# A change to a kernel

A Trainium2 kernel in raw Bass. Each change is traced through the code before it is run; then its result is given, and at the end why.

## The inputs

The reference program's inputs, by name, type and shape:

~~~text
L0_attn_a_hidden_states: float32 [16, 1024, 256]
L0_attn_a_Wq: float32 [256, 256]
L0_attn_a_Wk: float32 [256, 256]
L0_attn_a_Wv: float32 [256, 256]
L0_attn_a_Wb: float32 [256, 4]
L0_attn_a_conv_q_w: float32 [256, 4]
L0_attn_a_conv_k_w: float32 [256, 4]
L0_attn_a_conv_v_w: float32 [256, 4]
L0_attn_a_local_w: float32 [256, 7]
L0_attn_a_mid_w: float32 [256, 25]
L0_attn_a_r_w1: float32 [312, 624]
L0_attn_a_r_b1: float32 [624]
L0_attn_a_r_w2: float32 [624, 16]
L0_attn_a_r_b2: float32 [16]
L0_attn_a_mix_w: float32 [4, 64]
L0_attn_a_onorm_w: float32 [64]
L0_attn_a_Wo: float32 [256, 256]
L0_attn_b_w_qkv: float32 [768, 256]
L0_attn_b_w_out: float32 [256, 256]
L0_ffn_slot_init: float32 [64, 256]
L0_ffn_slot_scale: float32 [64, 1]
L0_ffn_w1: float32 [128, 512]
L0_ffn_b1: float32 [128]
L0_ffn_w2: float32 [64, 128]
L0_ffn_b2: float32 [64]
L0_ffn_gru_wih: float32 [768, 256]
L0_ffn_gru_whh: float32 [768, 256]
L0_ffn_gru_bih: float32 [768]
L0_ffn_gru_bhh: float32 [768]
L0_ffn_wv: float32 [256, 256]
L0_ffn_bv: float32 [256]
L0_ffn_wo: float32 [256, 256]
L0_ffn_bo: float32 [256]
L0_ffn_tau: float32 [1]
~~~

## The kernel

This version passes the check below. Parts that the changes do not touch are left out, as marked.

~~~python
from collections import namedtuple
from contextlib import ExitStack
import numpy as np
import concourse.bass as bass
from concourse import mybir
ALU = mybir.AluOpType
ACT = mybir.ActivationFunctionType
AX = mybir.AxisListType
F32 = mybir.dt.float32
BF16 = mybir.dt.bfloat16
P = 128
SEQS, L, D = 16, 1024, 256
T = L // P
HALVES = D // P
BANK = 512
NB = L // BANK
H, DH = 4, 64
# ... lines 18 to 20 left out
MID_STEPS, LOCAL_STEPS = -(-MID // SHIFTS), -(-LOCAL // SHIFTS)
PAD = SHIFTS * (MID_STEPS - 1)
PATHS = 4
FEATS = 14 * H
HID = 2 * (D + FEATS)
HC = -(-HID // P)
HLAST = HID - (HC - 1) * P
# ... lines 28 to 34 left out
CHUNK = 32
BLOCKS = P // CHUNK
def chain_of(eng, sem):
    count = [0]
    def settle(ins):
        count[0] += 1
        ins.then_inc(sem, 1)
        eng.wait_ge(sem, count[0])
    return settle
def bc(ap, n):
    return ap.unsqueeze(len(ap.shape)).to_broadcast(list(ap.shape) + [n])
# ... lines 46 to 49 left out
def clear(nc, s):
    nums = [x.num for x in s]
    nc.sync.sem_clear(range(min(nums), max(nums) + 1))
    nc.all_engine_barrier()
def setup(nc, w, k, ps, s):
    with ExitStack() as tmp:
        def sb(name, shape, dt=F32):
            return tmp.enter_context(nc.sbuf_tensor(name, shape, dt))
# ... lines 58 to 119 left out
            def _(pool):
                nc.gpsimd.memset(mean64[:], 1.0 / SLOTS).then_inc(s.const, 1)
                nc.gpsimd.memset(k.mhalf[:], -0.5).then_inc(s.const, 1)
                nc.gpsimd.memset(k.xn[:, :, D:D + 1], 1.0).then_inc(s.const, 1)
# ... lines 124 to 189 left out
def layer_norm(nc, k, ps, s, x, load=None):
    with nc.Block() as block:
        if load is not None:
            @block.sync
            def _(sp):
                sp.dma_start(x[:], load).then_inc(s.x_in, 16)
        @block.vector
        def _(dve):
# ... lines 198 to 206 left out
            nc.vector.tensor_scalar(k.vare[:], k.mv[:, :, 1], EPS, None, ALU.add).then_inc(s.var, 1)
# ... lines 208 to 215 left out
        def _(pool):
            pool.wait_ge(s.var, 1)
            nc.gpsimd.tensor_tensor(k.rstd[:], k.vare[:], k.mhalf[:, 0:T], ALU.pow).then_inc(s.rstd, 1)
        @block.tensor
        def _(pe):
            for n in range(NB):
                for a in range(HALVES):
                    for i in range(BANK // P):
                        t = n * (BANK // P) + i
                        pe.wait_ge(s.xn, t + 1)
                        last = nc.tensor.transpose(ps[:, HALVES * n + a, i * P:(i + 1) * P],
                                                   k.xn[:, t, a * P:(a + 1) * P], k.ident[:])
                    last.then_inc(s.turned, 1)
        @block.scalar
        def _(act):
            for n in range(NB):
                act.wait_ge(s.turned, HALVES * n + 1)
                nc.scalar.activation(k.xnT[:, 0, n * BANK:(n + 1) * BANK], ps[:, HALVES * n, :], ACT.Copy)
    clear(nc, s)
def project_and_convolve(nc, k, m, rep, pre, vT, acc, ps, s):
    outs = [vT, m.kT, m.qT]
    sq = [x[:].rearrange("p t d -> p (t d)").rearrange("p (a l) -> p a l", a=HALVES) for x in (m.local_tm, m.mid_tm)]
    with nc.Block() as block:
        @block.gpsimd
        def _(pool):
            nc.gpsimd.memset(pre[:, :, :, 0:3], 0.0).then_inc(s.padded, 1)
            pool.wait_ge(s.padded, 1)
            nc.gpsimd.memset(rep[:, :, 0:PAD + SHIFTS - 1], 0.0).then_inc(s.padded, 1)
        @block.sync
        def _(sp):
            sp.wait_ge(s.padded, 2)
            sp.wait_ge(s.silu, HALVES)
            for sh in range(SHIFTS):
                for g in range(P // CG):
                    sp.dma_start(rep[CG * sh:CG * (sh + 1), g::P // CG, PAD + sh:PAD + L],
                                 vT[CG * g:CG * (g + 1), :, 0:L - sh]).then_inc(s.rep, 16)
            sp.wait_ge(s.rep, 16 * SHIFTS * (P // CG))
        @block.tensor
        def _(pe):
# ... lines 255 to 265 left out
            for t in range(T):
                for c in range(HALVES):
                    last = nc.tensor.matmul(ps[:, 4, t * H:(t + 1) * H], k.xnT[:, c, t * P:(t + 1) * P],
                                            k.wb[:, c, :], start=(t == 0 and c == 0), stop=(c == HALVES - 1),
                                            skip_group_check=True)
# ... lines 271 to 292 left out
        def _(act):
            def evacuate(i):
                for a in range(HALVES):
                    for n in range(NB):
# ... lines 297 to 300 left out
                        nc.scalar.activation(pre[:, i % 2, a, 3 + n * BANK:3 + (n + 1) * BANK], ps[:, u % 4, :],
                                             ACT.Copy).then_inc(s.pre, 1)
# ... lines 303 to 316 left out
            for u in range(T // 2):
                act.wait_ge(s.turned, u + 1)
                nc.scalar.activation(m.v_tm[:, 2 * u:2 * u + 2, :].rearrange("p t d -> p (t d)"), ps[:, u, :],
                                     ACT.Copy).then_inc(s.tm, 1)
# ... lines 321 to 355 left out
def long_convolutions(nc, k, m, rep, A, TT, bounce, ps, s):
    Xd = m.delta_tm
# ... lines 358 to 366 left out
    def rows(b):
# ... lines 368 to 370 left out
    with nc.Block() as block:
        @block.gpsimd
        def _(pool):
            nc.gpsimd.memset(X, 0.0).then_inc(s.zeroed, 1)
            pool.wait_ge(s.zeroed, 1)
            nc.gpsimd.memset(X.rearrange("p i j -> p (i j)")[:, 0:CHUNK * CHUNK:CHUNK + 1], 1.0).then_inc(s.zeroed, 1)
            pool.wait_ge(s.zeroed, 2)
            nc.gpsimd.memset(TT, 0.0).then_inc(s.zeroed, 1)
            pool.wait_ge(s.zeroed, 3)
            nc.gpsimd.memset(Xd[:], 0.0).then_inc(s.zeroed, 1)
            nc.gpsimd.tensor_tensor(m.rn[:], m.ss[:], k.mhalf[:].rearrange("p (i n) -> p i n", i=2),
                                    ALU.pow).then_inc(s.rnorm, 1)
        @block.sync
        def _(sp):
            sp.wait_ge(s.a, T)
            for b in range(BLOCKS):
                sp.dma_start(bounce[0, b].rearrange("g r c -> r g c"),
                             heads(A, P)[rows(b), :, rows(b)]).then_inc(s.blocks_out, 16)
# ... lines 389 to 395 left out
            sp.wait_ge(s.zeroed, 4)
# ... lines 397 to 405 left out
        def _(pe):
            for u in range(T // 2):
                if u >= 2:
                    pe.wait_ge(s.a, 2 * (u - 1))
                for j in range(2):
                    t = 2 * u + j
                    for h in range(H):
                        part = slice(DH * (h % 2), DH * (h % 2) + DH)
# ... lines 414 to 418 left out
            for u, (c, a, n) in enumerate(units):
                steps, base = ((MID_STEPS, 0), (LOCAL_STEPS, MID_STEPS))[c]
# ... lines 421 to 445 left out
        def _(act):
            for c, dst in enumerate((m.mid_tm, m.local_tm)):
                for u in range(4 * c, 4 * c + 4):
                    a, n = units[u][1:]
                    act.wait_ge(s.conv, u + 1)
                    nc.scalar.activation(out_cm(a, n * BANK, BANK), ps[:, u % 4, :].rearrange("p (r d) -> p r d", d=D),
                                         ACT.Copy).then_inc(s.evac, 1)
                if c:
                    act.wait_ge(s.inverse_out, 32)
                for v in range(T // 2):
                    act.wait_ge(s.turned, c * (T // 2) + v + 1)
                    nc.scalar.activation(dst[:, 2 * v:2 * v + 2, :].rearrange("p t d -> p (t d)"),
                                         ps[:, 4 + v, :], ACT.Copy).then_inc(s.tm, 1)
        @block.vector
        def _(dve):
            settle = chain_of(dve, s.dve)
            settle(nc.vector.reciprocal(m.negd[:], m.ss[:, 0, :]))
            settle(nc.vector.tensor_tensor(m.negd[:], m.negd[:], m.beta[:], ALU.mult))
            settle(nc.vector.tensor_scalar(m.negd[:], m.negd[:], -1.0, None, ALU.mult))
            for u in range(T // 2):
                dve.wait_ge(s.gram, u + 1)
                for odd in range(2):
                    nc.vector.tensor_tensor(
                        heads(A, P)[:, 2 * u * H + odd:(2 * u + 2) * H:2],
                        ps[:, 4 + 2 * (u % 2) + odd, :].rearrange("p (g n) -> p g n", n=P),
                        bc(m.negd[:, 2 * u * H + odd:(2 * u + 2) * H:2], P), ALU.mult).then_inc(s.a, 1)
            dve.wait_ge(s.zeroed, 2)
            dve.wait_ge(s.blocks, 16)
            for i in range(1, CHUNK):
                settle(nc.vector.tensor_tensor(product[:, 0:i, 0:i], block_a[:, i:i + 1, 0:i].to_broadcast([P, i, i]),
                                               X[:, 0:i, 0:i].rearrange("p j c -> p c j"), ALU.mult))
                last = nc.vector.tensor_reduce(X[:, i, 0:i], product[:, 0:i, 0:i], AX.X, ALU.add)
                if i < CHUNK - 1:
                    settle(last)
                else:
                    last.then_inc(s.inverse, 1)
            dve.wait_ge(s.inverse, 1)
            nc.vector.tensor_copy(XT, X.rearrange("p i j -> p j i")).then_inc(s.inverse, 1)
            dve.wait_ge(s.rnorm, 1)
            settle(nc.vector.tensor_tensor(m.e[:], m.rn[:, 0, :], m.beta[:], ALU.mult))
# ... lines 486 to 694 stand in the diff
        def sb(name, shape):
            return tmp.enter_context(nc.sbuf_tensor(name, shape, F32))
        cross = sb("ro_cross", [P, 2, T, D])
        square = sb("ro_square", [P, 1, T, D])
        F = sb("ro_f", [P, T, FEATS])
        var = sb("ro_var", [P, T, PATHS * H])
        FT = sb("ro_ft", [FEATS, L])
        h1T = sb("ro_h1", [P, HC, L])
        lg = sb("ro_lg", [P, T * H, PATHS])
        red = sb("ro_red", [P, T * H])
        paths = [m.local_tm, m.mid_tm, m.delta_tm, m.v_tm]
# ... lines 706 to 710 left out
        with nc.Block() as block:
            @block.gpsimd
            def _(pool):
                for n, (i, j) in enumerate(pairs):
                    if n >= 2:
                        pool.wait_ge(s.crossed, n - 1)
                    nc.gpsimd.tensor_tensor(cross[:, n % 2], paths[i][:], paths[j][:], ALU.mult).then_inc(s.cross, 1)
            @block.scalar
            def _(act):
# ... lines 720 to 724 left out
                for n in range(NB):
                    act.wait_ge(s.ft_ps, n + 1)
                    nc.scalar.activation(FT[:, n * BANK:(n + 1) * BANK], ps[0:FEATS, n, :], ACT.Copy).then_inc(s.ft, 1)
                for n in range(NB):
                    for c in range(HC):
                        u = n * HC + c
                        rows = P if c < HC - 1 else HLAST
                        act.wait_ge(s.h1_ps, u + 1)
                        nc.scalar.activation(h1T[0:rows, c, n * BANK:(n + 1) * BANK], ps[0:rows, 2 + u % 4, :], ACT.Silu,
                                             bias=k.rb1[0:rows, c:c + 1]).then_inc(s.h1, 1)
# ... lines 735 to 738 left out
            def _(dve):
# ... lines 740 to 768 left out
                nc.vector.tensor_tensor(lg[:], lg[:], bc(red[:], PATHS), ALU.subtract).then_inc(s.shifted, 1)
# ... lines 770 to 775 left out
            def _(pe):
# ... lines 777 to 781 left out
                for n in range(NB):
                    for c in range(HC):
                        u = n * HC + c
                        rows = P if c < HC - 1 else HLAST
# ... lines 786 to 796 left out
                for t in range(T):
                    for c in range(HC):
                        rows = P if c < HC - 1 else HLAST
                        last = nc.tensor.matmul(ps[:, 6, t * H * PATHS:(t + 1) * H * PATHS], h1T[0:rows, c, t * P:(t + 1) * P],
                                                k.rw2[0:rows, c, :], start=(t == 0 and c == 0), stop=(c == HC - 1),
                                                skip_group_check=True)
                last.then_inc(s.logits, 1)
    clear(nc, s)
def mix_and_project(nc, k, m, ps, s):
    with ExitStack() as tmp:
        def sb(name, shape):
            return tmp.enter_context(nc.sbuf_tensor(name, shape, F32))
        part = [sb(f"mi_part{i}", [P, T, D]) for i in range(PATHS)]
# ... lines 810 to 820 left out
        with nc.Block() as block:
            @block.gpsimd
            def _(pool):
                nc.gpsimd.tensor_tensor(by_head(part[2]), by_head(paths[2]), weight(2), ALU.mult).then_inc(s.part, 1)
                pool.wait_ge(s.mixed, 1)
                nc.gpsimd.tensor_tensor(weighted[:], mixed[:], k.mixw[:].unsqueeze(1).to_broadcast([P, T, D]),
                                        ALU.mult).then_inc(s.weighted, 1)
                pool.wait_ge(s.scale_in, 1)
                nc.gpsimd.tensor_tensor(ms[:, 3, :], ms[:, 2, :], k.mhalf[:, 0:T * H], ALU.pow).then_inc(s.scale, 1)
            @block.vector
            def _(dve):
# ... lines 832 to 837 left out
                dve.wait_ge(s.part, 1)
                nc.vector.tensor_tensor(mixed[:], part[0][:], part[2][:], ALU.add).then_inc(s.mixed, 1)
# ... lines 840 to 850 left out
                for u in range(T // 2):
                    rows = slice(2 * u * H, (2 * u + 2) * H)
# ... lines 853 to 862 left out
            def _(act):
                act.wait_ge(s.mixed, 1)
                nc.scalar.activation(flat(sq), flat(mixed), ACT.Square).then_inc(s.square, 1)
                act.wait_ge(s.weighted, 1)
                act.wait_ge(s.sq_free, 1)
                nc.scalar.activation(flat(sq), flat(weighted), ACT.Square).then_inc(s.square, 1)
                for n in range(NB):
                    act.wait_ge(s.turned, HALVES * n + 1)
                    nc.scalar.activation(oT[:, 0, n * BANK:(n + 1) * BANK], ps[:, HALVES * n, :], ACT.Copy).then_inc(s.ot0, 1)
            @block.tensor
            def _(pe):
# ... lines 874 to 881 left out
                for t in range(T):
# ... lines 883 to 885 left out
                    for a in range(HALVES):
                        last = nc.tensor.matmul(ps[:, 4 + t // 2, (t % 2) * D:(t % 2 + 1) * D], oT[:, a, t * P:(t + 1) * P],
                                                k.wo[:, a, :], start=(t % 2 == 0 and a == 0), stop=(a == HALVES - 1),
                                                skip_group_check=True)
# ... lines 890 to 892 left out
def slot_ffn(nc, k, ps, s, tag, store=None):
    with ExitStack() as tmp:
        def sb(name, shape):
            return tmp.enter_context(nc.sbuf_tensor(name, shape, F32))
# ... lines 897 to 911 left out
        with nc.Block() as block:
            @block.tensor
            def _(pe):
# ... lines 915 to 929 left out
                for n in range(NB):
# ... lines 931 to 933 left out
                    last.then_inc(s.at_ps, 1)
# ... lines 935 to 966 left out
            def _(act):
                for n in range(NB):
                    act.wait_ge(s.h_ps, n + 1)
                    nc.scalar.activation(hT[:, n * BANK:(n + 1) * BANK], ps[:, n, :], ACT.Gelu,
                                         bias=k.hbias[:, 0:1]).then_inc(s.h, 1)
                act.wait_ge(s.shifted, 1)
                nc.scalar.activation(alpha[:].rearrange("p t n -> p (t n)"), alpha[:].rearrange("p t n -> p (t n)"),
                                     ACT.Exp).then_inc(s.exp, 1)
                for n in range(NB):
                    act.wait_ge(s.at_ps, n + 1)
                    nc.scalar.activation(alphaT[:, n * BANK:(n + 1) * BANK], ps[0:SLOTS, 4 + n, :],
                                         ACT.Copy).then_inc(s.alphat, 1)
                act.wait_ge(s.rz_in, 1)
                nc.scalar.activation(rz[:], rz[:], ACT.Tanh, scale=0.5).then_inc(s.rz, 1)
                act.wait_ge(s.n_in, 1)
                nc.scalar.activation(new[:], new[:], ACT.Tanh).then_inc(s.n, 1)
            @block.vector
            def _(dve):
# ... lines 985 to 1025 left out
                for u in range(T // 2):
                    dve.wait_ge(s.out, u + 1)
                    xs = k.x1[:, 2 * u:2 * u + 2, :].rearrange("p t d -> p (t d)")
                    nc.vector.tensor_tensor(xs, xs, ps[:, u, :], ALU.add).then_inc(s.x_out, 1)
            if store is not None:
                @block.sync
                def _(sp):
                    sp.wait_ge(s.x_out, T // 2)
                    sp.dma_start(store, k.x1[:]).then_inc(s.stored, 16)
                    sp.wait_ge(s.stored, 16)
    clear(nc, s)
GH = 4
AG = AH // GH
NBUF = 3
# ... lines 1040 to 1046 left out
def softmax_attention(nc, k, ps, s, stacked):
    with ExitStack() as tmp:
        def sb(name, shape, dt=F32):
            return tmp.enter_context(nc.sbuf_tensor(name, shape, dt))
        qs = sb("sa_qs", [P, NBUF, GH, L], BF16)
        ks = sb("sa_ks", [P, NBUF, GH, L], BF16)
# ... lines 1053 to 1059 left out
        with ExitStack() as early:
# ... lines 1061 to 1073 left out
            def max_pe(pe, g, first, n):
# ... lines 1075 to 1079 left out
                for t, j, c in PIECES[first:first + n]:
                    bank = take(pe)
# ... lines 1082 to 1090 left out
            def max_dve(dve, g, first, n):
                for t, j, c in PIECES[first:first + n]:
                    bank = give(dve)
# ... lines 1094 to 1096 left out
            def turn_max_pe(pe, g):
                pe.wait_ge(s.nm, g + 1)
                for n in range(NB):
                    bank = take(pe)
# ... lines 1101 to 1104 left out
            def turn_max_dve(dve, settle, g):
# ... lines 1106 to 1111 left out
                for n in range(NB):
                    bank = give(dve)
# ... lines 1114 to 1140 left out
            def sums_pe(pe, g, st):
                n, kt = STEPS[st]
                off = max(0, kt * P - n * BANK)
                if kt == 0 and g * NB + n:
                    pe.wait_ge(s.o_out, g * NB + n)
# ... lines 1146 to 1152 left out
            def turn_sums_pe(pe, g, n):
                pe.wait_ge(s.o_out, g * NB + n + 1)
                bank = take(pe)
# ... lines 1156 to 1158 left out
            def sums_dve(dve, g, n):
                dve.wait_ge(s.sums, g * len(STEPS) + (n + 1) * (BANK // P) + n * (BANK // P))
                nc.vector.tensor_copy(osb[:], ps[:, 7, :]).then_inc(s.o_out, 1)
            def turn_sums_dve(dve, settle, g, n):
                bank = give(dve).rearrange("p (i j c) -> p i j c", i=BANK // P, j=GH)
# ... lines 1164 to 1170 left out
            with nc.Block() as block:
                @block.gpsimd
                def _(pool):
                    nc.gpsimd.memset(va[:, :, :, AD:AD + 1], 1.0).then_inc(s.const, 1)
                    pool.wait_ge(s.const, 1)
                    nc.gpsimd.memset(ks[NCOMB * AD:QROWS], 1.0).then_inc(s.const, 1)
                    pool.wait_ge(s.const, 2)
                    for u in range(2 * HALVES * NB):
                        i, a, n = u // (HALVES * NB), u // NB % HALVES, u % NB
                        cols = slice(n * BANK, (n + 1) * BANK)
                        pool.wait_ge(s.second, u + 1)
                        nc.gpsimd.tensor_tensor(parts[i][:, 2, a, cols], rest[:, u % 2, :], parts[i][:, 1, a, cols],
                                                ALU.subtract).then_inc(s.third, 1)
                @block.tensor
                def _(pe):
# ... lines 1186 to 1194 left out
                    for t in range(T):
                        for c in range(HALVES):
                            last = nc.tensor.matmul(ps[:, 4 + t // 2, (t % 2) * D:(t % 2 + 1) * D],
                                                    k.xnT[:, c, t * P:(t + 1) * P], k.wqkvT[:, c, 2 * D:3 * D],
                                                    start=(t % 2 == 0 and c == 0), stop=(c == HALVES - 1),
                                                    skip_group_check=True)
# ... lines 1201 to 1220 left out
                def _(act):
                    for u in range(2 * HALVES * NB):
# ... lines 1223 to 1225 left out
                        nc.scalar.activation(parts[i][:, 0, a, cols], ps[:, u % 4, :], ACT.Copy).then_inc(s.first, 1)
                        act.wait_ge(s.rest, u + 1)
                        nc.scalar.activation(parts[i][:, 1, a, cols], rest[:, u % 2, :], ACT.Copy).then_inc(s.second, 1)
                    for u in range(T // 2):
                        act.wait_ge(s.v_ps, u + 1)
                        nc.scalar.activation(va[:, 2 * u:2 * u + 2, :, 0:AD],
                                             ps[:, 4 + u, :].rearrange("p (t h d) -> p t h d", t=2, h=AH),
                                             ACT.Copy).then_inc(s.v_out, 1)
# ... lines 1234 to 1245 left out
                def _(dve):
                    settle = chain_of(dve, s.dve)
                    for u in range(2 * HALVES * NB):
                        i, a, n = u // (HALVES * NB), u // NB % HALVES, u % NB
                        dve.wait_ge(s.first, u + 1)
# ... lines 1251 to 1273 left out
                def _(sp):
# ... lines 1275 to 1283 left out
                    def rows(g):
# ... lines 1285 to 1298 left out
        with nc.Block() as block:
            @block.tensor
            def _(pe):
                for n in range(NB):
                    for a in range(HALVES):
                        for i in range(BANK // P):
                            last = nc.tensor.transpose(ps[:, HALVES * n + a, i * P:(i + 1) * P],
                                                       otm[:, n * (BANK // P) + i, a * P:(a + 1) * P], k.ident[:])
                        last.then_inc(s.turned, 1)
                for t in range(T):
# ... lines 1309 to 1311 left out
                    for a in range(HALVES):
                        last = nc.tensor.matmul(ps[:, 4 + t // 2, (t % 2) * D:(t % 2 + 1) * D], oT[:, a, t * P:(t + 1) * P],
                                                k.woutT[:, a, :], start=(t % 2 == 0 and a == 0), stop=(a == HALVES - 1),
                                                skip_group_check=True)
# ... lines 1316 to 1318 left out
            def _(act):
                for n in range(NB):
                    act.wait_ge(s.turned, HALVES * n + 1)
                    nc.scalar.activation(oT[:, 0, n * BANK:(n + 1) * BANK], ps[:, HALVES * n, :], ACT.Copy).then_inc(s.ot0, 1)
            @block.vector
            def _(dve):
                for n in range(NB):
                    dve.wait_ge(s.turned, HALVES * n + 2)
                    nc.vector.tensor_copy(oT[:, 1, n * BANK:(n + 1) * BANK], ps[:, HALVES * n + 1, :]).then_inc(s.ot1, 1)
                for u in range(T // 2):
                    dve.wait_ge(s.out, u + 1)
                    xs = k.x1[:, 2 * u:2 * u + 2, :].rearrange("p t d -> p (t d)")
                    nc.vector.tensor_tensor(xs, xs, ps[:, 4 + u, :], ALU.add)
        nc.sync.sem_clear(range(stacked[0].num, stacked[-1].num + 1))
        clear(nc, s)
LN_SEMS = "x_in dve var rstd xn turned"
SEMS = {
    "ln": LN_SEMS,
# ... lines 1337 to 1344 stand in the diff
          "values_ps values out x_out stored dve",
    "sa": "const first second third rest qk_ps v_ps v_out ring_ready ring_free nm m_parts m_rows scores exp sums o_out "
          "turned ot0 ot1 out dve",
}
def build(nc, w, y):
    with ExitStack() as ctx:
        def sb(name, shape, dt=F32):
            return ctx.enter_context(nc.sbuf_tensor(name, shape, dt))
        ps = ctx.enter_context(nc.psum_tensor("ps", [P, 8, BANK], F32))
        k = named(
            "Constants",
# ... lines 1356 to 1361 left out
            ident=sb("ident", [P, P]), identb=sb("identb", [P, 4 * P], BF16),
            incl=sb("incl", [P, P]),
# ... lines 1364 to 1374 left out
        stacked = [ctx.enter_context(nc.semaphore(f"sa_stacked{g}")) for g in range(AG)]
        x_view = w["x"].rearrange("b (t p) d -> b p t d", p=P)
        y_view = y.rearrange("b (t p) d -> b p t d", p=P)
        bounce = nc.dram_tensor("bounce", [3, BLOCKS, T * H, CHUNK, CHUNK], F32, kind="Internal").ap()
        setup(nc, w, k, ps, s["su"])
        with nc.Fori(0, SEQS) as b:
            with ExitStack() as first:
                def sf(name, shape):
                    return first.enter_context(nc.sbuf_tensor(name, shape, F32))
                m = named(
                    "DeltaTensors",
                    kT=sf("kT", [P, HALVES, L]), qT=sf("qT", [P, HALVES, L]),
                    v_tm=sf("v_tm", [P, T, D]), k_tm=sf("k_tm", [P, T, D]), ev=sf("ev", [P, T, D]),
                    beta=sf("beta", [P, T * H]), ss=sf("ss", [P, 2, T * H]),
                    rn=sf("rn", [P, 2, T * H]), negd=sf("negd", [P, T * H]), e=sf("e", [P, T * H]),
                    prob=sf("prob", [P, T * H, PATHS]),
                    local_tm=sf("local_tm", [P, T, D]), mid_tm=sf("mid_tm", [P, T, D]),
                    delta_tm=sf("delta_tm", [P, T, D]))
                layer_norm(nc, k, ps, s["ln"], k.x1, load=x_view[b])
                with ExitStack() as inner:
                    pre = inner.enter_context(nc.sbuf_tensor("pre", [P, 2, HALVES, 3 + L], F32))
                    TT = pre[:].rearrange("p i a l -> p (i a l)")[:, 0:T * H * P].rearrange("p (t n) -> p t n", t=T)
                    A = inner.enter_context(nc.sbuf_tensor("A", [P, T, H * P], F32))
                    va = A[:].rearrange("p t n -> p (t n)").rearrange("p (i a l) -> p i a l", i=2, a=HALVES)
# ... lines 1399 to 1406 stand in the diff
            slot_ffn(nc, k, ps, s["ff"], "ffa")
            layer_norm(nc, k, ps, s["ln"], k.x1)
            softmax_attention(nc, k, ps, s["sa"], stacked)
            layer_norm(nc, k, ps, s["ln"], k.x1)
            slot_ffn(nc, k, ps, s["ff"], "ffb", store=y_view[b])
def laid_out(inputs):
    def a(name):
        return np.asarray(inputs[name])
    def lags(w, taps, steps):
        padded = np.zeros((D, SHIFTS * steps), w.dtype)
        padded[:, :taps] = w[:, ::-1]
        return padded.reshape(GROUPS, CG, steps, SHIFTS).transpose(3, 1, 2, 0).reshape(P, steps * GROUPS)
    def rows(v, n):
# ... lines 1420 to 1422 left out
    out = {
# ... lines 1424 to 1427 left out
        "Wo": a(own + "Wo"), "onorm": np.tile(a(own + "onorm_w"), P // DH)[:, None],
        "mixw": rows(a(own + "mix_w"), P),
        "rw1": a(own + "r_w1"), "rb1": a(own + "r_b1"), "rw2": a(own + "r_w2"), "rb2": rows(a(own + "r_b2"), P),
        "ident": np.eye(P, dtype=np.float32),
        "identb": np.tile(np.eye(P, dtype=np.float32), (1, 4)),
        "incl": (j >= i).astype(np.float32),
        "causal": np.where(j > i, NEG, 0.0).astype(np.float32),
        "causalT": np.where(i > j, NEG, 0.0).astype(np.float32),
        "ones2": ((i // DH) == j[:, 0:2]).astype(np.float32),
        "tau": rows(a(ffn + "tau"), P), "slot_init": a(ffn + "slot_init"), "slot_scale": a(ffn + "slot_scale"),
# ... lines 1438 to 1455 left out
~~~

## The check

Each version is built for the chip and then run in the instruction-level simulator with its race detector on. The run must end, and the outputs must be finite and agree with the reference within bounds. A version can fail by a data race, a semaphore race, a deadlock, NaN or inf, wrong values, a read of memory that it has not written, or a refusal by the build. The simulator fills memory that was never written with NaN and refuses most reads of bytes that still belong to an earlier tile. The race detector takes semaphore waits and drains, with what follows from them, as order. Queue order serves between TensorE's matmuls and transposes, except in the row-tile case below; on another engine it does not order a compute instruction's write after an earlier compute instruction's read, whatever the distance. It also counts as data races, when nothing orders them, two engines on one PSUM bank and 32-partition quadrant, reads included; two matmuls from different row tiles of one tiling mode into one bank and quadrant; and two Pool instructions in which different Q7 cores both read or both write the same 16 partitions, the cores being counted from each operand's start partition. A wait on an engine's compute instruction covers its earlier compute instructions. Most reads of SBUF or PSUM bytes last written under another tensor's name are refused, padding included.

## Change 1, to the kernel above

~~~diff
--- before.py
+++ after.py
@@ -486,209 +486,197 @@
             nc.vector.tensor_tensor(m.ev[:].rearrange("p t (h d) -> p (t h) d", h=H),
                                     m.v_tm[:].rearrange("p t (h d) -> p (t h) d", h=H), bc(m.e[:], DH), ALU.mult)
     clear(nc, s)
-def invert_tiles(nc, k, m, A, TT, ps, s):
+def delta_rule(nc, k, m, A, TT, ps, s):
     Xd = m.delta_tm[:].rearrange("p t (h n) -> p (t h) n", n=2 * CHUNK)
-    C, HALF, HP = CHUNK, 2 * CHUNK, H * P
+    C, HALF = CHUNK, 2 * CHUNK
     B0, B1, B2, B3 = (slice(C * b, C * (b + 1)) for b in range(BLOCKS))
     TOP, LOW = slice(0, HALF), slice(HALF, P)
+    KSU, O, ST, KQ, AT_T, L5, L6 = 0, 1, 2, (3, 4), 5, 6, 7
     with ExitStack() as tmp:
         def sb(name, shape):
             return tmp.enter_context(nc.sbuf_tensor(name, shape, F32))
-        AT5 = sb("ib_at5", [P, 2, H, P])
-        AT6 = sb("ib_at6", [HALF, 4, H, HALF])
-        Z = sb("ib_z", [P, 2, H, P])
-        Y6 = sb("ib_y6", [P, 2, H, HALF])
+        AT5 = sb("dr_at5", [P, 2, H, P])
+        AT6 = sb("dr_at6", [HALF, 4, H, HALF])
+        Z = sb("dr_z", [P, 2, H, P])
+        Y6 = sb("dr_y6", [P, 2, H, HALF])
+        S = sb("dr_s", [P, HALVES, P])
+        r = sb("dr_r", [P, 2, D])
+        u = sb("dr_u", [P, 2, D])
+        attnT = sb("dr_attn", [P, 2, H * P])
         def tile(ap, t):
             return ap[:, t, :].rearrange("p (h n) -> p h n", h=H)
-        def bank(b, n):
-            return ps[:, b, 0:H * n].rearrange("p (h n) -> p h n", h=H)
-        def y5(t):
-            return ps[:, 2 + t % 2, 0:H * C].rearrange("p (h n) -> p h n", h=H)
-        def x10(t):
-            return ps[:, 2 + t % 2, H * C:2 * H * C].rearrange("p (h n) -> p h n", h=H)
-        def t01(t):
-            return ps[:, 2 + t % 2, 2 * H * C:4 * H * C].rearrange("p (h n) -> p h n", h=H)
-        stages = [(step, step - 1, step - 2, step - 3, step - 4) for step in range(T + 4)]
+        def bank(b, n, first=0):
+            return ps[:, b, first:first + H * n].rearrange("p (h n) -> p h n", h=H)
+        y5, x10, t01 = bank(L5, C), bank(L5, C, H * C), bank(L5, HALF, 2 * H * C)
+        at, y6, t6 = bank(AT_T, P), bank(L6, HALF), bank(AT_T, HALF)
+        steps = [(step, step - 1, step - 2, step - 3, step - 4, step - 5) for step in range(T + 5)]
         with nc.Block() as block:
             @block.gpsimd
             def _(pool):
                 nc.gpsimd.memset(AT5[:], 0.0).then_inc(s.zeroed, 1)
                 nc.gpsimd.memset(Z[:], 0.0).then_inc(s.zeroed, 1)
+                nc.gpsimd.memset(S[:], 0.0).then_inc(s.zeroed, 1)
             @block.tensor
             def _(pe):
-                for t0, t1, t2, t3, t4 in stages:
-                    if 0 <= t0 < T:
-                        if t0 >= 2:
-                            pe.wait_ge(s.at5, 2 * (t0 - 1))
-                            pe.wait_ge(s.at6, t0 - 1)
+                for t0, t1, t2, t3, t4, t in steps:
+                    if t >= 0:
+                        b = t % 2
+                        if t:
+                            pe.wait_ge(s.attn, 2 * t)
                         for h in range(H):
-                            last = nc.tensor.transpose(bank(t0 % 2, P)[:, h], tile(A, t0)[:, h], k.ident[:])
+                            rows = slice(DH * (h % 2), DH * (h % 2) + DH)
+                            last = nc.tensor.matmul(ps[:, KQ[h % 2], h * P:(h + 1) * P], m.kT[rows, h // 2, t * P:(t + 1) * P],
+                                                    m.qT[rows, h // 2, t * P:(t + 1) * P],
+                                                    start=(h < 2), stop=True, skip_group_check=True)
+                        last.then_inc(s.kq, 1)
+                        if t:
+                            pe.wait_ge(s.state, 2 * t)
+                        for a in range(HALVES):
+                            last = nc.tensor.matmul(ps[:, KSU, a * P:(a + 1) * P], m.kT[:, a, t * P:(t + 1) * P], S[:, a, :],
+                                                    start=(a == 0), stop=True, skip_group_check=True)
+                        last.then_inc(s.ks, 1)
+                    if t0 < T:
+                        if t4 > 0:
+                            pe.wait_ge(s.t6, t4)
+                        elif t0 > 0:
+                            pe.wait_ge(s.at6, t0)
+                        for h in range(H):
+                            last = nc.tensor.transpose(at[:, h], tile(A, t0)[:, h], k.ident[:])
                         last.then_inc(s.at_ps, 1)
+                    if t >= 0:
+                        if t:
+                            pe.wait_ge(s.o_out, t)
+                        for a in range(HALVES):
+                            nc.tensor.matmul(ps[:, O, a * P:(a + 1) * P], m.qT[:, a, t * P:(t + 1) * P], S[:, a, :],
+                                             start=(a == 0), stop=False, skip_group_check=True)
                     if 0 <= t1 < T:
                         pe.wait_ge(s.at5, 2 * (t1 + 1))
-                        if t1 >= 2:
-                            pe.wait_ge(s.x10, t1 - 1)
-                            pe.wait_ge(s.t01, t1 - 1)
-                            pe.wait_ge(s.t23, t1 - 1)
+                        if t1:
+                            pe.wait_ge(s.z, 2 * t1)
+                        if t2 > 0:
+                            pe.wait_ge(s.x10, t2)
+                            pe.wait_ge(s.t01, t2)
+                            pe.wait_ge(s.t23, t2)
                         for h in range(H):
-                            last = nc.tensor.matmul(y5(t1)[:, h], AT5[:, t1 % 2, h, :], Xd[:, t1 * H + h, 0:C],
+                            last = nc.tensor.matmul(y5[:, h], AT5[:, t1 % 2, h, :], Xd[:, t1 * H + h, 0:C],
                                                     start=(h == 0), stop=True, skip_group_check=True)
                         last.then_inc(s.y5_ps, 1)
+                    if t >= 0:
+                        pe.wait_ge(s.r, t + 1)
+                        pe.wait_ge(s.t6, t + 1)
+                        for h in range(H):
+                            last = nc.tensor.matmul(ps[:, KSU, D + h * DH:D + (h + 1) * DH], TT[:, t, h * P:(h + 1) * P],
+                                                    r[:, b, h * DH:(h + 1) * DH], start=False, stop=True,
+                                                    skip_group_check=True)
+                        last.then_inc(s.u_ps, 1)
                     if 0 <= t2 < T:
-                        pe.wait_ge(s.z, 2 * (t2 + 1))
+                        pe.wait_ge(s.z, 2 * min(t1 + 1, T))
                         for h in range(H):
-                            nc.tensor.matmul(x10(t2)[:, h], tile(TT, t2)[:, h], Z[:, t2 % 2, h, 0:C],
+                            nc.tensor.matmul(x10[:, h], tile(TT, t2)[:, h], Z[:, t2 % 2, h, 0:C],
                                              start=(h == 0), stop=True, skip_group_check=True)
                         for h in range(H):
-                            last = nc.tensor.matmul(t01(t2)[:, h], Z[:, t2 % 2, h, :],
+                            last = nc.tensor.matmul(t01[:, h], Z[:, t2 % 2, h, :],
                                                     tile(TT, t2)[:, h].rearrange("p (b n) -> p b n", n=C)[:, 1::2],
                                                     start=False, stop=True, skip_group_check=True)
                         last.then_inc(s.x_ps, 1)
+                    if t >= 0:
+                        pe.wait_ge(s.u, t + 1)
+                        if t < T - 1:
+                            for a in range(HALVES):
+                                last = nc.tensor.matmul(ps[:, ST, a * P:(a + 1) * P], m.k_tm[:, t, a * P:(a + 1) * P],
+                                                        u[:, b, a * P:(a + 1) * P], start=(t == 0 and a == 0), stop=False,
+                                                        skip_group_check=True)
+                            last.then_inc(s.s_ps, 1)
+                        pe.wait_ge(s.attn, 2 * (t + 1))
+                        for h in range(H):
+                            last = nc.tensor.matmul(ps[:, O, h * DH:(h + 1) * DH], attnT[:, b, h * P:(h + 1) * P],
+                                                    u[:, b, h * DH:(h + 1) * DH], start=False, stop=True,
+                                                    skip_group_check=True)
+                        last.then_inc(s.o, 1)
                     if 0 <= t3 < T:
                         pe.wait_ge(s.x10, t3 + 1)
                         pe.wait_ge(s.at6, t3 + 1)
-                        if t3 >= 2:
-                            pe.wait_ge(s.y6, t3 - 1)
+                        if t3:
+                            pe.wait_ge(s.y6, t3)
                         for h in range(H):
-                            last = nc.tensor.matmul(bank(4 + t3 % 2, HALF)[LOW, h], AT6[:, t3 % 4, h, :],
-                                                    Xd[TOP, t3 * H + h, :], start=(h == 0), stop=True,
-                                                    skip_group_check=True)
+                            last = nc.tensor.matmul(y6[LOW, h], AT6[:, t3 % 4, h, :], Xd[TOP, t3 * H + h, :],
+                                                    start=(h == 0), stop=True, skip_group_check=True)
                         last.then_inc(s.y6_ps, 1)
                     if 0 <= t4 < T:
                         pe.wait_ge(s.y6, t4 + 1)
                         pe.wait_ge(s.t23, t4 + 1)
-                        if t4 >= 2:
-                            pe.wait_ge(s.t6, t4 - 1)
+                        pe.wait_ge(s.at6, min(t0 + 1, T))
+                        if t4:
+                            pe.wait_ge(s.t6, t4)
                         for h in range(H):
-                            last = nc.tensor.matmul(bank(6 + t4 % 2, HALF)[TOP, h], Y6[LOW, t4 % 2, h, :],
-                                                    tile(TT, t4)[LOW, h, HALF:P], start=(h == 0), stop=True,
-                                                    skip_group_check=True)
+                            last = nc.tensor.matmul(t6[TOP, h], Y6[LOW, t4 % 2, h, :], tile(TT, t4)[LOW, h, HALF:P],
+                                                    start=(h == 0), stop=True, skip_group_check=True)
                         last.then_inc(s.t_ps, 1)
             @block.vector
             def _(dve):
-                dve.wait_ge(s.zeroed, 2)
-                for t0, t1, t2, t3, t4 in stages:
-                    if 0 <= t0 < T:
+                settle = chain_of(dve, s.dve)
+                dve.wait_ge(s.zeroed, 3)
+                for t0, t1, t2, t3, t4, t in steps:
+                    b = t % 2
+                    if t >= 0:
+                        dve.wait_ge(s.ks, t + 1)
+                        settle(nc.vector.tensor_tensor(r[:, b, :].rearrange("p (h d) -> p h d", h=H),
+                                                       ps[:, KSU, 0:D].rearrange("p (h d) -> p h d", h=H),
+                                                       bc(m.negd[:, t * H:(t + 1) * H], DH), ALU.mult))
+                        nc.vector.tensor_tensor(r[:, b, :], r[:, b, :], m.ev[:, t, :], ALU.add).then_inc(s.r, 1)
+                        for odd in range(2):
+                            nc.vector.tensor_tensor(attnT[:, b, :].rearrange("p (h n) -> p h n", h=H)[:, odd::2],
+                                                    ps[:, KQ[odd], :].rearrange("p (h n) -> p h n", h=H)[:, odd::2],
+                                                    k.incl[:].unsqueeze(1).to_broadcast([P, H // 2, P]), ALU.mult)\
+                                .then_inc(s.attn, 1)
+                    if t0 < T:
                         dve.wait_ge(s.at_ps, t0 + 1)
                         if t0 >= 2:
                             dve.wait_ge(s.y5_ps, t0 - 1)
-                        nc.vector.tensor_copy(AT5[B0, t0 % 2, :, B1], bank(t0 % 2, P)[B0, :, B1]).then_inc(s.at5, 1)
-                        nc.vector.tensor_copy(AT5[B2, t0 % 2, :, B3], bank(t0 % 2, P)[B2, :, B3]).then_inc(s.at5, 1)
+                        nc.vector.tensor_copy(AT5[B0, t0 % 2, :, B1], at[B0, :, B1]).then_inc(s.at5, 1)
+                        nc.vector.tensor_copy(AT5[B2, t0 % 2, :, B3], at[B2, :, B3]).then_inc(s.at5, 1)
                         if t0 >= 4:
                             dve.wait_ge(s.y6_ps, t0 - 3)
-                        nc.vector.tensor_copy(AT6[:, t0 % 4], bank(t0 % 2, P)[TOP, :, HALF:P]).then_inc(s.at6, 1)
+                        nc.vector.tensor_copy(AT6[:, t0 % 4], at[TOP, :, HALF:P]).then_inc(s.at6, 1)
                     if 0 <= t2 < T:
                         dve.wait_ge(s.x_ps, t2 + 1)
-                        nc.vector.tensor_copy(Xd[B1, t2 * H:(t2 + 1) * H, 0:C], x10(t2)[B1]).then_inc(s.x10, 1)
-                        nc.vector.tensor_copy(tile(TT, t2)[B0, :, B1], t01(t2)[B0, :, 0:C]).then_inc(s.t01, 1)
+                        nc.vector.tensor_copy(Xd[B1, t2 * H:(t2 + 1) * H, 0:C], x10[B1]).then_inc(s.x10, 1)
+                        nc.vector.tensor_copy(tile(TT, t2)[B0, :, B1], t01[B0, :, 0:C]).then_inc(s.t01, 1)
+                    if t >= 0:
+                        if t < T - 1:
+                            dve.wait_ge(s.s_ps, t + 1)
+                            for part in (TOP, LOW):
+                                nc.vector.tensor_copy(S[part, :, part],
+                                                      ps[part, ST, 0:D].rearrange("p (a n) -> p a n", a=2)[:, :, part])\
+                                    .then_inc(s.state, 1)
+                        dve.wait_ge(s.o, t + 1)
+                        nc.vector.tensor_tensor(m.delta_tm[:, t, :].rearrange("p (h d) -> p h d", h=H),
+                                                ps[:, O, 0:D].rearrange("p (h d) -> p h d", h=H),
+                                                bc(m.rn[:, 1, t * H:(t + 1) * H], DH), ALU.mult).then_inc(s.o_out, 1)
             @block.scalar
             def _(act):
                 act.wait_ge(s.zeroed, 2)
-                for t0, t1, t2, t3, t4 in stages:
+                for t0, t1, t2, t3, t4, t in steps:
                     if 0 <= t1 < T:
                         act.wait_ge(s.y5_ps, t1 + 1)
                         if t1 >= 2:
                             act.wait_ge(s.x_ps, t1 - 1)
-                        nc.scalar.activation(Z[B1, t1 % 2, :, B0], y5(t1)[B1], ACT.Copy).then_inc(s.z, 1)
-                        nc.scalar.activation(Z[B3, t1 % 2, :, B2], y5(t1)[B3], ACT.Copy).then_inc(s.z, 1)
+                        nc.scalar.activation(Z[B1, t1 % 2, :, B0], y5[B1], ACT.Copy).then_inc(s.z, 1)
+                        nc.scalar.activation(Z[B3, t1 % 2, :, B2], y5[B3], ACT.Copy).then_inc(s.z, 1)
+                    if t >= 0:
+                        act.wait_ge(s.u_ps, t + 1)
+                        nc.scalar.activation(u[:, t % 2, :], ps[:, KSU, D:2 * D], ACT.Copy).then_inc(s.u, 1)
                     if 0 <= t2 < T:
                         act.wait_ge(s.x_ps, t2 + 1)
-                        nc.scalar.activation(tile(TT, t2)[B2, :, B3], t01(t2)[B2, :, C:HALF], ACT.Copy).then_inc(s.t23, 1)
+                        nc.scalar.activation(tile(TT, t2)[B2, :, B3], t01[B2, :, C:HALF], ACT.Copy).then_inc(s.t23, 1)
                     if 0 <= t3 < T:
                         act.wait_ge(s.y6_ps, t3 + 1)
                         if t3 >= 2:
                             act.wait_ge(s.t_ps, t3 - 1)
-                        nc.scalar.activation(Y6[LOW, t3 % 2], bank(4 + t3 % 2, HALF)[LOW], ACT.Copy).then_inc(s.y6, 1)
+                        nc.scalar.activation(Y6[LOW, t3 % 2], y6[LOW], ACT.Copy).then_inc(s.y6, 1)
                     if 0 <= t4 < T:
                         act.wait_ge(s.t_ps, t4 + 1)
-                        nc.scalar.activation(tile(TT, t4)[TOP, :, HALF:P], bank(6 + t4 % 2, HALF)[TOP],
-                                             ACT.Copy).then_inc(s.t6, 1)
-    clear(nc, s)
-def recurrence(nc, k, m, TT, ps, s):
-    with ExitStack() as tmp:
-        S = tmp.enter_context(nc.sbuf_tensor("re_s", [P, HALVES, P], F32))
-        r = tmp.enter_context(nc.sbuf_tensor("re_r", [P, 2, D], F32))
-        u = tmp.enter_context(nc.sbuf_tensor("re_u", [P, 2, D], F32))
-        attnT = tmp.enter_context(nc.sbuf_tensor("re_attn", [P, 2, H * P], F32))
-        KS, U, O, ST, KQ = 0, 2, 4, 6, (7, 3)
-        with nc.Block() as block:
-            @block.gpsimd
-            def _(pool):
-                nc.gpsimd.memset(S[:], 0.0).then_inc(s.zeroed, 1)
-            @block.tensor
-            def _(pe):
-                pe.wait_ge(s.zeroed, 1)
-                for t in range(T):
-                    b = t % 2
-                    if t:
-                        pe.wait_ge(s.attn, 2 * t)
-                    for h in range(H):
-                        rows = slice(DH * (h % 2), DH * (h % 2) + DH)
-                        last = nc.tensor.matmul(ps[:, KQ[h % 2], h * P:(h + 1) * P], m.kT[rows, h // 2, t * P:(t + 1) * P],
-                                                m.qT[rows, h // 2, t * P:(t + 1) * P],
-                                                start=(h < 2), stop=True, skip_group_check=True)
-                    last.then_inc(s.kq, 1)
-                    if t:
-                        pe.wait_ge(s.state, 2 * t)
-                    for a in range(HALVES):
-                        last = nc.tensor.matmul(ps[:, KS + b, a * P:(a + 1) * P], m.kT[:, a, t * P:(t + 1) * P], S[:, a, :],
-                                                start=(a == 0), stop=True, skip_group_check=True)
-                    last.then_inc(s.ks, 1)
-                    if t >= 2:
-                        pe.wait_ge(s.o_out, t - 1)
-                    for a in range(HALVES):
-                        nc.tensor.matmul(ps[:, O + b, a * P:(a + 1) * P], m.qT[:, a, t * P:(t + 1) * P], S[:, a, :],
-                                         start=(a == 0), stop=False, skip_group_check=True)
-                    pe.wait_ge(s.r, t + 1)
-                    for h in range(H):
-                        last = nc.tensor.matmul(ps[:, U, h * DH:(h + 1) * DH], TT[:, t, h * P:(h + 1) * P],
-                                                r[:, b, h * DH:(h + 1) * DH], start=(h == 0), stop=True,
-                                                skip_group_check=True)
-                    last.then_inc(s.u_ps, 1)
-                    pe.wait_ge(s.u, t + 1)
-                    if t < T - 1:
-                        for a in range(HALVES):
-                            last = nc.tensor.matmul(ps[:, ST, a * P:(a + 1) * P], m.k_tm[:, t, a * P:(a + 1) * P],
-                                                    u[:, b, a * P:(a + 1) * P], start=(t == 0 and a == 0), stop=False,
-                                                    skip_group_check=True)
-                        last.then_inc(s.s_ps, 1)
-                    pe.wait_ge(s.attn, 2 * (t + 1))
-                    for h in range(H):
-                        last = nc.tensor.matmul(ps[:, O + b, h * DH:(h + 1) * DH], attnT[:, b, h * P:(h + 1) * P],
-                                                u[:, b, h * DH:(h + 1) * DH], start=False, stop=True,
-                                                skip_group_check=True)
-                    last.then_inc(s.o, 1)
-            @block.vector
-            def _(dve):
-                settle = chain_of(dve, s.dve)
-                for t in range(T):
-                    b = t % 2
-                    dve.wait_ge(s.ks, t + 1)
-                    settle(nc.vector.tensor_tensor(r[:, b, :].rearrange("p (h d) -> p h d", h=H),
-                                                   ps[:, KS + b, 0:D].rearrange("p (h d) -> p h d", h=H),
-                                                   bc(m.negd[:, t * H:(t + 1) * H], DH), ALU.mult))
-                    nc.vector.tensor_tensor(r[:, b, :], r[:, b, :], m.ev[:, t, :], ALU.add).then_inc(s.r, 1)
-                    dve.wait_ge(s.kq, t + 1)
-                    for odd in range(2):
-                        nc.vector.tensor_tensor(attnT[:, b, :].rearrange("p (h n) -> p h n", h=H)[:, odd::2],
-                                                ps[:, KQ[odd], :].rearrange("p (h n) -> p h n", h=H)[:, odd::2],
-                                                k.incl[:].unsqueeze(1).to_broadcast([P, H // 2, P]), ALU.mult)\
-                            .then_inc(s.attn, 1)
-                    if t < T - 1:
-                        dve.wait_ge(s.s_ps, t + 1)
-                        nc.vector.tensor_copy(S[0:DH, :, 0:DH], ps[0:DH, ST, 0:D].rearrange("p (a n) -> p a n", a=2)[:, :, 0:DH])\
-                            .then_inc(s.state, 1)
-                        nc.vector.tensor_copy(S[DH:P, :, DH:P], ps[DH:P, ST, 0:D].rearrange("p (a n) -> p a n", a=2)[:, :, DH:P])\
-                            .then_inc(s.state, 1)
-                    dve.wait_ge(s.o, t + 1)
-                    nc.vector.tensor_tensor(m.delta_tm[:, t, :].rearrange("p (h d) -> p h d", h=H),
-                                            ps[:, O + b, 0:D].rearrange("p (h d) -> p h d", h=H),
-                                            bc(m.rn[:, 1, t * H:(t + 1) * H], DH), ALU.mult).then_inc(s.o_out, 1)
-            @block.scalar
-            def _(act):
-                for t in range(T):
-                    act.wait_ge(s.u_ps, t + 1)
-                    nc.scalar.activation(u[:, t % 2, :], ps[:, U, 0:D], ACT.Copy).then_inc(s.u, 1)
+                        nc.scalar.activation(tile(TT, t4)[TOP, :, HALF:P], t6[TOP], ACT.Copy).then_inc(s.t6, 1)
     clear(nc, s)
 def route(nc, k, m, ps, s):
     with ExitStack() as tmp:
@@ -1337,8 +1325,7 @@
     "su": "loaded all_in const dve prepared hs pe back",
     "pc": "padded proj pre conv silu beta tanh turned tm squared sums rep dve",
     "lc": "conv evac turned tm gram a zeroed rnorm blocks_out blocks inverse inverse_out inverse_in dve",
-    "ib": "zeroed at_ps at5 at6 y5_ps z x_ps x10 t01 t23 y6_ps y6 t_ps t6",
-    "re": "zeroed kq attn ks r u_ps u s_ps state o o_out dve",
+    "dr": "zeroed at_ps at5 at6 y5_ps z x_ps x10 t01 t23 y6_ps y6 t_ps t6 kq attn ks r u_ps u s_ps state o o_out dve",
     "ro": "cross crossed square squared feats ft_ps ft h1_ps h1 logits shifted exp dve",
     "mi": "part mixed weighted scale_in scale square sq_free normed turned ot0 ot1 out dve",
     "ff": "h_ps h logits shifted exp alpha gathered at_ps alphat gi git_ps git gates rz_in rz n_in n mem memt_ps memt "
@@ -1399,8 +1386,7 @@
                     with nc.sbuf_tensor("rep", [P, GROUPS, PAD + L], F32) as rep:
                         project_and_convolve(nc, k, m, rep, pre, va[:, 0], va[:, 1], ps, s["pc"])
                         long_convolutions(nc, k, m, rep, A, TT, bounce, ps, s["lc"])
-                    invert_tiles(nc, k, m, A, TT, ps, s["ib"])
-                    recurrence(nc, k, m, TT, ps, s["re"])
+                    delta_rule(nc, k, m, A, TT, ps, s["dr"])
                 route(nc, k, m, ps, s["ro"])
                 mix_and_project(nc, k, m, ps, s["mi"])
             layer_norm(nc, k, ps, s["ln"], k.x1)
~~~

### Trace

1. Hunks in order.
- `invert_tiles` and `recurrence` become one `delta_rule`. Its SBUF tensors are AT5, AT6, Z, Y6, S, r, u and attnT.
- PSUM banks are now 0 (KS in columns 0:256, U in 256:512), 1 O, 2 ST, 3 and 4 KQ, 5 (transposes and t6), 6 (y5, x10, t01) and 7 (y6). All are single-buffered.
- There are 13 steps, with recurrence index `t = step - 5`.
- Pool gains the S memset. PE loses `pe.wait_ge(s.zeroed, 1)`, and DVE loses `dve.wait_ge(s.kq, t + 1)`.
- DVE and ACT streams interleave both jobs. SEMS merges "ib" and "re" into "dr", and `build` makes one call.

2. Indices. T = 8, so step runs 0..12, t0 0..12 (guarded `t0 < T`), and t -5..7. The guards `t >= 0` and `0 <= tN < T` cover the rest. Columns: y5 0:128, x10 128:256, t01 256:512, t6 0:256, all within 512. `TOP`/`LOW` equal the old 0:DH and DH:P for S, since HALF = DH = 64.

3. Is S zero before PE reads it in `ks`(0) at step 5? DVE does `dve.wait_ge(s.zeroed, 3)` before any `at5`, and PE waits `s.at5` at step 1. The order follows from that. Z is covered by ACT's wait for 2, as Z is the second memset. ACT never touches S.

4. Bank 0. `ks`(t) has `start=(a == 0)`, which clears the bits of the whole bank. U then runs with `start=False` into 256:512. The Trainium skill's PSUM page says that such a matmul overwrites where the bit is clear, so no sum with U(t-1) arises.
- DVE reading KS while PE writes U? PE waits `s.r, t + 1`, which follows the settled multiply that reads KS.
- `ks`(t+1) against ACT's U read? PE waited `s.u, t + 1` in the previous step.
- DVE's last KS read is covered by `s.state, 2 * t`. At t = 7 this asks 14, and t = 0..6 give 14. Closed.

5. KQ without its wait. DVE waits `s.ks, t + 1`, and the PE queue has kq(t) before ks(t). The check says that a wait on an engine's compute instruction covers its earlier compute instructions, and the TensorE page has matmuls completing in program order. Bank 3 receives only rows 0:64 and bank 4 only rows 64:128, so no two row tiles meet in a bank. Overwriting is guarded by `s.attn, 2 * t`. Closed; `kq` is only an unused count.

6. Banks 1 and 2. O(t) waits `s.o_out, t` before its start. Later head matmuls add with `start=False`, and nothing else touches bank 1. ST starts only at t = 0, a = 0, then accumulates. ST(t) follows `s.state, 2 * t`, so DVE's read is over. The S overwrite follows `s.s_ps`, which covers the ks and O matmuls that read S.

7. Bank 5, shared by transposes and t6.
- Steps 1..4: transposes wait `s.at6, t0`.
- Step 4: t6(0) waits `at6 >= min(5, 8) = 5`, so DVE has read this step's transposes. The at5 copies precede at6 on DVE.
- Step 5: transposes wait `t6 >= 1`, ACT's read of t6(0). at6 >= 5 was waited in step 4.
- Step 8: no transposes; t6(4) waits at6 >= 8 and t6 >= 4.
- Step 11: t6(7) waits t6 >= 7.

DVE and ACT reads are separated by the PE chain. Transposes use the full array, and t6 always uses rows 64:128, so no two row tiles of one mode meet here.

8. Bank 6, middle trip, step 4: t1 = 3, t2 = 2. y5(3) waits z >= 6 and x10, t01, t23 >= 2, so indices 0 and 1 are evacuated. x10(2) waits z >= 8, so ACT has read y5(3) before the x10 start clears bits and before PE writes. The readers of x10/t01 (DVE on B1, B0) and t23 (ACT on B2) are in different quadrants.

9. Bank 6, tail, step 9: t1 = 8, so the y5 block and its three waits vanish, yet x10(7) overwrites x10(6). Are the reads of index 6 finished?
- z >= 16 says nothing about t23(6), which ACT issues later in step 8.
- DVE: PE waits `s.state` >= 8 with t = 4. That increment comes from t = 3 in step 8, after DVE's x10(6) and t01(6) copies.
- ACT: before U(4), PE waits `s.t6` >= 5. t6(4) is ACT's last instruction of step 8, after t23(6).

Both waits stand before the x block of step 9. Closed, by transitive cover.

10. Bank 7: y6(t3) waits `s.y6, t3`, ACT's read of the previous one. The first trip has no earlier occupant.

11. TT completeness before U(t). t6(t) is waited by `s.t6, t + 1`; t23(t) is earlier on ACT. t01(t) by DVE came in step t+2, before the `s.r, t + 1` of step t+5. For t = 7, t01(7) is step 9 and r(7) step 12. Closed.

12. Xd aliases `m.delta_tm`. DVE writes delta_tm[:, t] in step t+5. The last Xd reader for tile t is y6(t) in step t+3, which ACT waits for on the way to t6(t), and PE waits for t6(t) before o(t). DVE's wait on `s.o` orders the overwrite. Later tiles' Xd slices are disjoint.

13. SBUF ring reuse.
- AT5 waits y5_ps t0-1, AT6 waits y6_ps t0-3, Z waits x_ps t1-1, Y6 waits t_ps t3-1.
- r and attnT (depth 2): DVE waited `s.o` of t-2 and t-1 before reuse. u: PE's reads of u(t-2) precede u_ps(t).
- The second r op reads the first's output after `settle`, so DVE's same-engine hazard is met.
- Each tensor is fully written, or zeroed, over what is read.

14. Deadlock, step 5 by hand.
- PE: kq(0), ks(0), transposes(5), O(0), y5(4), then waits r(0) and t6(0).
- DVE: ks(0) gives r(0), attn, then at5/at6(5), needing y5_ps >= 4 and y6_ps >= 2, both from earlier steps.
- ACT: z(4), then waits u_ps, which PE gives after r.
- PE: x(3) after z >= 10; ACT's u; s_ps; o; y6(2); t6(1) after at6 >= 6.
- DVE: x_ps, s_ps, o in PE's order. ACT: u, t23, y6, t6 in PE's order.

Every wait points to an earlier step or to an earlier item in this order. Step 12: only t = 7 remains; no s_ps is asked, and o(7) arrives.

15. Space. AT5, AT6 and Z are 4096 B each, Y6 2048, S 1024, r 2048, u 2048, attnT 4096: 23552 B, against 14336 before. With A (16384) and pre (16432) that is 56368 B above the DeltaTensors. `mix_and_project` holds four parts of 8192 B plus its square and oT data at the same level, but its allocations are partly left out. The growth is 9216 B and rep is already freed, so no shortage is shown.

16. Semaphores. "dr" has 25 names where two sets had 26. Each is incremented by one engine only, and `clear` still follows the block. All operands keep their old engine and memory forms.

17. Weighing: no fault was found. The riskiest access is x10(7) into bank 6 in step 9, without the y5 waits; `pe.wait_ge(s.state, 2 * t)` and `pe.wait_ge(s.t6, t + 1)` close it. What remains is doubt about left-out allocations. The forecast is a pass.

Verdict before the run: it passes the check (chance of passing: 92 in 100).

### Result

The version passed the check.

## Why change 1 passed

A near version failed with a data race:

~~~text
RaceCondition: Single-core race (core 0)
READ(pre) without proper synchronization with prior op WRITE(pre) which is Activation instruction #81, but this READ is only synchronized with Activation instructions through #79.
Prior Instruction I-1799 : ACT Activation wait:S[dr_t_ps]>=4 out=[dt.float32@pre_set+1600:[[4108, 64], [128, 4], [1, 64]]] in=[dt.float32@ps_set+2560:[[4096, 64], [1, 256]], 0, 1, 0] func=ActivationFunctionType.Copy  update:S[dr_t6]++1
[cut]
~~~

From that version to this one:

~~~diff
--- before.py
+++ after.py
@@ -564,4 +564,5 @@
                     if t >= 0:
                         pe.wait_ge(s.r, t + 1)
+                        pe.wait_ge(s.t6, t + 1)
                         for h in range(H):
                             last = nc.tensor.matmul(ps[:, KSU, D + h * DH:D + (h + 1) * DH], TT[:, t, h * P:(h + 1) * P],
~~~

The place most easily broken is PE's read of `TT[:, t, h * P:(h + 1) * P]` in the U matmuls, after ACT writes the last block of that tile with `update` on `s.t6`. The line that keeps it right is `pe.wait_ge(s.t6, t + 1)`, the only line by which the near version differs.

For t = 0 to 2 (steps 5 to 7) the transposes wait `pe.wait_ge(s.t6, t4)` with t4 = t + 1, so they cover U by accident. In step 8, `if t0 < T:` is false and that wait is gone. The message's write waits `dr_t_ps>=4` and starts at 1600 = 3 × 512 + 64, which is tile 3, columns 64 on: t6(3), issued by ACT at the end of step 7. ACT's order there ends t23(5), y6(4), t6(3). PE's `pe.wait_ge(s.t23, t2)` with t2 = 6 reaches t23(5), two instructions short, which agrees with #81 against #79. The reader is not named; likely U(3).

The deciding rule is the check's: waits and what follows from them give order between engines. The Trainium skill's overview agrees that engines synchronise only through semaphores. The same line also orders ACT's t23(6) read before x10(7) in step 9 (not run apart).

On a chip. No chip run of this version is shown, and a pass in the simulator leaves that open.

The trace in hindsight. The forecast was right. Step 11 decided it: it tied U(t) to `s.t6, t + 1`, which the near version's race confirms. It did not note that the transposes' wait ends after step 7, so that the line becomes necessary at t = 3. Step 9 found the second duty of the same line correctly, with `s.t6` >= 5. One count there is false: "the y5 block and its three waits vanish"; that block has five waits in steady state, on `at5`, `z`, `x10`, `t01` and `t23`, three of them on the x10, t01 and t23 reads. The pass settles step 15's doubt about left-out allocations.

To carry over. When two software-pipelined loops are merged, check each cross-engine read in the steps where one loop's guard has gone false: a wait inside that guarded block may have been covering the other loop's operand, so the reader needs its own wait on the last writer unless another wait still covers that writer.
